# A change to a kernel

A Trainium2 kernel in raw Bass. Each change is traced through the code before it is run; then its result is given, and at the end why.

## The inputs

From the reference program:

~~~python
kernel_name = 'mk_macaron_d2_jaxref_r8_16af80'
~~~

The reference program's inputs, by name, type and shape:

~~~text
L0_attn_x: float32 [4, 1024, 128]
L0_attn_Wqkv: float32 [384, 128]
L0_attn_Wout: float32 [128, 128]
L0_attn_bout: float32 [128]
L0_ffn_router_w: float32 [8, 128]
L0_ffn_expert_bias: float32 [8]
L0_ffn_w1: float32 [8, 256, 128]
L0_ffn_w3: float32 [8, 256, 128]
L0_ffn_w2: float32 [8, 128, 256]
L0_ffn_sw1: float32 [2, 256, 128]
L0_ffn_sw3: float32 [2, 256, 128]
L0_ffn_sw2: float32 [2, 128, 256]
L1_attn_in_proj_weight: float32 [3072, 128]
L1_attn_in_proj_bias: float32 [3072]
L1_attn_out_proj_weight: float32 [128, 1024]
L1_attn_out_proj_bias: float32 [128]
L1_ffn_w_gate: float32 [352, 128]
L1_ffn_w_up: float32 [352, 128]
L1_ffn_w_down: float32 [128, 352]
~~~

## The kernel

This version passes the check below. Parts that the changes do not touch are left out, as marked.

~~~python
import concourse.bass as bass
from concourse import mybir
from contextlib import ExitStack
F32 = mybir.dt.float32
F32R = mybir.dt.float32r
ALU = mybir.AluOpType
ACT = mybir.ActivationFunctionType
AX = mybir.AxisListType
P = 128
D = 128
NT = 32
QT = 4
W = QT * P
NW = NT // QT
EPS = 1e-5
SEQ1, PER = 4, 16
class Scope:
# ... lines 18 to 42 left out
    def sb(self, name, shape, dt=F32):
        return self.stack.enter_context(self.nc.sbuf_tensor(f"{self.name}_{name}", shape, dt))
    def ps(self, name, shape, dt=F32):
        return self.stack.enter_context(self.nc.psum_tensor(f"{self.name}_{name}", shape, dt))
# ... lines 47 to 49 left out
def need(engine, sem, n):
    if not isinstance(n, int) or n > 0:
        engine.wait_ge(sem, n)
# ... lines 53 to 67 left out
        last = nc.vector.bn_aggr(mv[:, 2 * k:2 * k + 2], stats[:, 6 * k:6 * k + 6])
# ... lines 69 to 103 left out
E_ROUTED, E_SHARED, HID = 8, 2, 256
E_ALL = E_ROUTED + E_SHARED
GU = 2 * HID
HC = HID // P
BIG = 3.0e38
TOKENS = NT * P
LIST_TILES = NT + E_ROUTED - 1
SLOT_TILES = 2 * LIST_TILES
SLOTS = SLOT_TILES * P
# ... lines 113 to 119 stand in the diff
        self.nc, self.d = nc, C["dram"]
        self.wh, self.wl = (s.sb(n, [P, E_ALL * GU], F32R) for n in ("wh", "wl"))
        self.w2 = s.sb("w2", [P, E_ALL * HC * D])
        self.rw, self.rb = s.sb("rw", [P, 32]), s.sb("rb", [P, E_ROUTED])
def keep_busy(nc, C, bank, n):
    for _ in range(n):
        nc.tensor.matmul(bank, C["identb"][:, :], C["after_query"][:, :], start=True, stop=True, skip_group_check=True)
def moe_stage(nc, C, name, Wt, turn, fp4=None):
    X, ident, xh, xl, rank = C["X"], C["ident"], C["xh"], C["xl"], C["rank"]
    wh, wl, w2, d = Wt.wh, Wt.wl, Wt.w2, C["dram"]
    y_dram, xs_dram = C["y_dram"], C["xs_dram"][turn]
    sent1, sent2, y_sent = C["sent1"], C["sent2"], C["y_sent"]
    SENT = 16 * NT * (turn + 1)
    uses = lambda u: len(range(u, QUADS, RING))
    tiles_of = lambda q: min(QT, SLOT_TILES - q * QT)
    held = lambda u: sum(tiles_of(q) for q in range(u, QUADS, RING))
    landed = lambda u, n: 16 * (turn * held(u) + min(QT * n, held(u)))
    NCHUNK = E_SHARED * HC
    ND = NW * NCHUNK
    COUNT2, GATES_AT = 6, 6
    with Scope(nc, name) as s:
        XN = s.sb("XN", [P, NT, ROW + 2])
# ... lines 142 to 155 stand in the diff
        own = s.sb("own", [1, SLOT_TILES], mybir.dt.int32)
        dest = s.sb("dest", [P, 2, NT], mybir.dt.int32)
        ones = s.sb("ones", [P, P])
        sg = [s.sb(f"sg{u}", [P, W]) for u in range(2)]
        h = [s.sb(f"h{u}", [P, W]) for u in range(2)]
        hT = [s.sb(f"hT{u}", [P, 2, HC, P]) for u in range(2)]
        xt = sg + h
        yT = s.sb("yT", [P, W])
        score_rows = [yT[:, :], hT[0][:, :, :, :].rearrange("p u c k -> p (u c k)")]
        router_zeroed, scores_kept, scores_turned = s.sem("router_zeroed"), s.sem("scores_kept"), s.sem("scores_turned")
        xq = [s.sb(f"xq{u}", [P, QT, ROW]) for u in range(RING)]
# ... lines 167 to 172 stand in the diff
        AHEAD = 3
        row_bank = lambda w: (tp[0][:, :], tp[1][:, :], gu[0][:, 0, :], gu[0][:, 1, :])[w % (AHEAD + 1)]
        score_bank = lambda half: gu[1][:, half, :]
        turned_scores = (pm, po)
        warm_table = s.sb("warm_table", [P, 1])
        PIECES, HIGH_AT, LOW_AT = 4, (9, 10, 11, 12), (15, 17, 19, 21)
        piece = lambda i: slice(i * E_ROUTED * GU // PIECES, (i + 1) * E_ROUTED * GU // PIECES)
# ... lines 180 to 182 left out
        w_high, w_low = s.sem("w_high"), s.sem("w_low")
# ... lines 184 to 186 left out
        rstep, gap_ready, exp_ready, gates_ready, counted, summed, owners_ready, dest_ready = (
            s.sem(x) for x in ("rstep", "gap_ready", "exp_ready", "gates_ready", "counted", "summed", "owners_ready", "dest_ready"))
        ones_set, tagged = s.sem("ones_set"), s.sem("tagged")
        gate_ready, up_ready, silu_ready, h_ready, h_used, yT_ready, y_turned, x_updated = (
            s.sem(x) for x in ("gate_ready", "up_ready", "silu_ready", "h_ready", "h_used", "yT_ready", "y_turned", "x_updated"))
        xq_loaded = [s.sem(f"xq_loaded{u}") for u in range(RING)]
        q_turned, q_high, q_low, gu_ready, q_silu, q_h, h_turned, hT_kept, yq_ready, yq_kept = (
            s.sem(x) for x in ("q_turned", "q_high", "q_low", "gu_ready", "q_silu", "q_h", "h_turned", "hT_kept", "yq_ready", "yq_kept"))
        PARTS = 4
        back = [[s.sem(f"back{k}{u}") for u in range(PARTS)] for k in range(2)]
        first_added, added = s.sem("first_added"), s.sem("added")
        LAST_FIRST = (LIST_TILES - 1) // QT
        ADD_FIRST, BACK_AT = 30, LAST_FIRST + RING
# ... lines 200 to 205 stand in the diff
            fwb = fw[:, :].rearrange("p (n b) -> p n b", b=BLK)
            fy, fm = (raw[:, u * NB * BLK:(u + 1) * NB * BLK].rearrange("p (n b) -> p n b", b=BLK) for u in range(2))
            fam, fsc, frs = (tot[:, :, :].rearrange("p e t -> p (e t)")[:, i * NB:(i + 1) * NB] for i in range(3))
            f_loaded, f_step, f_turned = s.sem("f_loaded"), s.sem("f_step"), s.sem("f_turned")
            F_FIRST, F_STEPS = 10, 8
        g_of, up_of = (lambda i: gu[0][:, i, :]), (lambda i: gu[1][:, i, :])
        with nc.Block() as block:
            @block.sync
            def _(sp):
                nr = E_ROUTED * GU
                sp.wait_ge(router_zeroed, 1)
                sp.dma_start(Wt.rw[:, 0:E_ROUTED], d["router_w"]).then_inc(router_loaded, 16)
                sp.dma_start(Wt.rb[:, :], d["router_b"].to_broadcast([P, E_ROUTED])).then_inc(router_loaded, 16)
                sp.dma_start(raw[:, nr:], d["sgu"]).then_inc(sgu_loaded, 16)
                sp.dma_start(raw[:, 0:nr], d["gu"]).then_inc(gu_loaded, 16)
# ... lines 221 to 223 left out
                sp.dma_start(w2[:, E_ROUTED * HC * D:], d["sw2"]).then_inc(w2_loaded, 16)
                sp.dma_start(w2[:, 0:E_ROUTED * HC * D], d["w2"]).then_inc(w2_loaded, 16)
                sp.dma_start(xs_dram, d["c_pad"]).then_inc(padded, 16)
                def load_back(k, parts=range(PARTS)):
                    for part in parts:
                        c = slice(part * NT * D // PARTS, (part + 1) * NT * D // PARTS)
                        sp.dma_start(YB[k][:, c], y_dram[k * TOKENS:(k + 1) * TOKENS, :].rearrange("(p t) c -> p (t c)", p=P)[:, c]).then_inc(back[k][part], 16)
                if fp4:
                    sp.wait_ge(w_low, 1 + PIECES)
# ... lines 233 to 236 left out
                            sp.dma_start(fw[0:k, o:o + P], d[n][a:a + k, :]).then_inc(f_loaded, 16)
                    sp.dma_start(fw[:, 6 * P:], d["w_down"]).then_inc(f_loaded, 16)
                sp.wait_ge(sent1, SENT)
                for q in range(QUADS):
                    if q == LIST_TILES // QT:
                        sp.wait_ge(sent2, SENT)
                    if q >= RING:
                        sp.wait_ge(y_sent[q % RING], landed(q % RING, q // RING))
                    if BACK_AT <= q < BACK_AT + PARTS:
                        if q == BACK_AT:
                            sp.wait_ge(y_sent[LAST_FIRST % RING], landed(LAST_FIRST % RING, LAST_FIRST // RING + 1))
                        load_back(0, (q - BACK_AT,))
                    rows_of = xs_dram[q * W:q * W + tiles_of(q) * P, :]
                    sp.dma_start(xq[q % RING][:, 0:tiles_of(q), :], rows_of.rearrange("(j p) c -> p j c", p=P)).then_inc(xq_loaded[q % RING], 16)
                for u in range(RING):
                    sp.wait_ge(y_sent[u], landed(u, uses(u)))
                if fp4:
                    sp.wait_ge(f_step, 1 + F_STEPS)
                load_back(1)
            @block.gpsimd
            def _(pool):
                g_ = nc.gpsimd
                I32 = mybir.dt.int32
                def send(k, sent):
                    for t in range(NT):
                        g_.indirect_dma_start(xs_dram, bass.IndirectOffsetOnAxis(dest[:, k, t:t + 1], 0), XN[:, t, 2 - XO[k]:2 - XO[k] + ROW], None).then_inc(sent, 16)
                        g_.tensor_copy(rest[:, :], ids[:, 0, :]).then_inc(rested, 1)
# ... lines 264 to 267 left out
                g_.tensor_copy(XN[:, :, D + 2:D + 3].bitcast(I32), ids[:, 0, :].unsqueeze(2)).then_inc(tagged, 1)
                g_.memset(XN[:, :, D + 3:D + 4], 1.0).then_inc(tagged, 1)
                g_.tensor_copy(XN[:, :, 0:1].bitcast(I32), ids[:, 1, :].unsqueeze(2)).then_inc(tagged, 1)
# ... lines 271 to 273 left out
                pool.wait_ge(dest_ready, 1)
# ... lines 275 to 278 left out
                pool.wait_ge(dest_ready, 2)
                send(1, sent2)
                for j in range(SLOT_TILES):
                    q = j // QT
                    pool.wait_ge(yq_kept, j + 1)
                    pool.wait_ge(xq_loaded[q % RING], 16 * (q // RING + 1))
                    g_.indirect_dma_start(y_dram, bass.IndirectOffsetOnAxis(xq[q % RING][:, j % QT, TAG[list_of(j)]:TAG[list_of(j)] + 1].bitcast(I32), 0),
                                          yq[q % RING][:, j % QT, :], None).then_inc(y_sent[q % RING], 16)
# ... lines 287 to 292 stand in the diff
                    o = e * GU + c * P
                    xw = slice(w * W, (w + 1) * W)
                    need(pe, silu_ready, n - 1)
                    for wt, xv, a, b in ((wh, xh, True, False), (wh, xl, False, False), (wl, xh, False, True)):
                        last = mm(g_of(n % 2), wt[:, o:o + P], xv[:, xw], start=a, stop=b)
                    last.then_inc(gate_ready, 1)
                    need(pe, h_ready, n - 1)
                    for wt, xv, a, b in ((wh, xh, True, False), (wh, xl, False, False), (wl, xh, False, True)):
                        last = mm(up_of(n % 2), wt[:, o + HID:o + HID + P], xv[:, xw], start=a, stop=b)
                    last.then_inc(up_ready, 1)
                def shared_down(n):
                    w, i = n // NCHUNK, n % NCHUNK
                    pe.wait_ge(h_ready, n + 1)
# ... lines 306 to 308 left out
                    mm(po[:, :], w2[:, o:o + D], h[n % 2][:, :], start=(i == 0), stop=(i == NCHUNK - 1)).then_inc(h_used, 1)
                def shared_turn(w):
                    pe.wait_ge(yT_ready, w + 1)
# ... lines 312 to 320 left out
                for w in range(-AHEAD, NW):
                    if w == 0:
                        pe.wait_ge(router_loaded, 32)
                    if w >= 0:
                        pe.wait_ge(copied, w + 1)
                        g = 32 * (w % QT)
                        mm(score_bank(w // QT)[g:g + 32, :], Wt.rw[:, :], xt[w % (AHEAD + 1)][:, :], start=True, stop=True).then_inc(routed, 1)
                    if w + AHEAD < NW:
                        need(pe, low_ready, w)
                        for j in range(QT):
                            t = (w + AHEAD) * QT + j
                            pe.wait_ge(xn_ready, t + 1)
                            last = nc.tensor.transpose(row_bank(w + AHEAD)[:, j * P:(j + 1) * P], XN[:, t, 2:2 + D], ident[:, :])
                        last.then_inc(xt_in_psum, 1)
                    if w == QT + 1:
                        turn_scores(0)
                turn_scores(1)
                pe.wait_ge(low_ready, NW)
                pe.wait_ge(w_low, 1)
                pe.wait_ge(w2_loaded, 32)
# ... lines 341 to 346 stand in the diff
                    if n in (0, COUNT2):
                        k = 1 if n else 0
                        pe.wait_ge(counted, k + 1)
                        pe.wait_ge(ones_set, 1)
                        pe.wait_ge(tables_loaded, 64)
                        cv = (one1, one2)[k][:, :, :].rearrange("p t e -> p (t e)")
                        mm(pm[:, 0:NT * 8], ones[:, :], cv, start=True, stop=True, skip_group_check=True)
# ... lines 354 to 408 stand in the diff
                        turn_rows(r // 2 + 2)
                    if r + 2 < PAIRS:
                        es[r + 2] = experts(r + 2)
                        gate_up(r + 2, es[r + 2])
                    down(r, es.pop(r))
                if fp4:
                    pe.wait_ge(f_step, 1 + F_STEPS)
                    pe.wait_ge(hT_kept, PAIRS)
                    pe.wait_ge(q_low, QUADS)
                    pe.wait_ge(q_h, PAIRS)
                    for bank, i in ((tp[0], 0), (pm, 1)):
                        for c, (a, k) in enumerate(IC):
                            o = (3 * i + c) * P
                            nc.tensor.transpose(bank[:, a:a + k], fw[0:k, o:o + P], ident[0:k, 0:k])
# ... lines 423 to 427 left out
            def _(act):
                a = nc.scalar
                a.activation(warm_table[:, :], ident[:, 0:1], ACT.Sqrt)
                act.wait_ge(var_ready, 1)
                a.activation(std[:, :], tmp[:, 0:NT], ACT.Sqrt).then_inc(std_ready, 1)
                for w in range(NW):
                    act.wait_ge(xt_in_psum, w + 1)
                    need(act, routed, w - AHEAD)
                    a.activation(xt[w % (AHEAD + 1)][:, :], row_bank(w), ACT.Copy).then_inc(copied, 1)
                    a.activation(xh[:, w * W:(w + 1) * W], row_bank(w), ACT.Copy).then_inc(high_ready, 1)
                    if w in (QT, NW - 1):
                        half = w // QT if w == NW - 1 else 0
                        act.wait_ge(routed, QT * (half + 1))
                        a.activation(score_rows[half], score_bank(half), ACT.Copy).then_inc(scores_kept, 1)
                    if w == 3:
# ... lines 443 to 448 stand in the diff
                        act.wait_ge(gap_ready, 1)
                        a.activation(ex[:, :], dif[:, :], ACT.Exp).then_inc(exp_ready, 1)
                    act.wait_ge(gate_ready, n + 1)
                    need(act, h_ready, n - 1)
                    a.activation(sg[n % 2][:, :], g_of(n % 2), ACT.Silu).then_inc(silu_ready, 1)
                    if n in HIGH_AT:
                        act.wait_ge(gu_loaded, 16)
                        c = piece(HIGH_AT.index(n))
                        a.activation(wh[:, c], raw[:, c], ACT.Copy).then_inc(w_high, 1)
                    if n % NCHUNK == 0 and n:
                        w = n // NCHUNK - 1
# ... lines 460 to 489 stand in the diff
                        high(r // 2 + 2)
                    if r + 2 < PAIRS:
                        silu(r + 2)
                    for u in range(2):
                        keep(2 * r + u)
            @block.vector
            def _(dve):
# ... lines 497 to 501 left out
                def normalise(w):
                    for j in range(QT):
                        t = w * QT + j
                        v.tensor_scalar(XN[:, t, 2:2 + D], X[:, t * D:(t + 1) * D], mv[:, 2 * t:2 * t + 1], rstd[:, t:t + 1],
                                        ALU.subtract, ALU.mult).then_inc(xn_ready, 1)
                def rest(w):
                    dve.wait_ge(high_ready, w + 1)
                    v.tensor_tensor(xl[:, w * W:(w + 1) * W], row_bank(w), xh[:, w * W:(w + 1) * W].bitcast(F32), ALU.subtract).then_inc(low_ready, 1)
                def shared_hidden(n):
                    dve.wait_ge(silu_ready, n + 1)
                    dve.wait_ge(up_ready, n + 1)
                    need(dve, h_used, n - 1)
                    v.tensor_tensor(h[n % 2][:, :], sg[n % 2][:, :], up_of(n % 2), ALU.mult).then_inc(h_ready, 1)
                def add_back(w):
                    dve.wait_ge(y_turned, w + 1)
                    xw = X[:, w * W:(w + 1) * W]
                    v.scalar_tensor_tensor(xw, tp[0][:, :], 0.5, xw, ALU.mult, ALU.add).then_inc(x_updated, 1)
                def low_weights(c, k):
                    dve.wait_ge(w_high, k)
                    v.tensor_tensor(wl[:, c], raw[:, c], wh[:, c].bitcast(F32), ALU.subtract).then_inc(w_low, 1)
                for w in range(AHEAD):
                    normalise(w)
                for w in range(NW):
                    rest(w)
                    if w + AHEAD < NW:
# ... lines 527 to 532 stand in the diff
                    st.done(v.tensor_tensor(eq[:, :, :], src[:, :, :], wide(m), ALU.is_equal))
                    st.done(v.tensor_tensor(eq[:, :, :], eq[:, :, :], rankv, ALU.mult))
                    st.done(v.tensor_reduce(r1[:, :], eq[:, :, :], AX.X, ALU.max))
                    v.tensor_tensor(one[:, :, :], eq[:, :, :], wide(r1), ALU.is_equal).then_inc(counted, 1)
                    dve.wait_ge(counted, k + 1)
                def order(k, hidden_at):
                    dve.wait_ge(summed, k + 1)
                    st.done(v.tensor_copy(tot[:, :, :], pm[:, 0:NT * 8].rearrange("p (t e) -> p e t", e=8)))
                    st.done(v.tensor_tensor_scan(incl[:, :], restart[:, :], tot[:, :, :].rearrange("p e t -> p (e t)"), 0.0, ALU.mult, ALU.add))
                    iv = incl[:, :].rearrange("p (e t) -> p e t", e=8)
                    st.count(v.tensor_tensor(pos[:, :, :], iv, tot[:, :, :], ALU.subtract))
# ... lines 544 to 551 left out
                def position(one, p, k):
                    st.done(v.tensor_tensor(one[:, :, :], one[:, :, :], pos[:, :, :].rearrange("p e t -> p t e"), ALU.mult))
                    st.done(v.tensor_reduce(p[:, :], one[:, :, :], AX.X, ALU.add))
                    v.tensor_scalar(dest[:, k, :], p[:, :], float(k * LIST_TILES * P), None, ALU.add).then_inc(dest_ready, 1)
                def owners(k, hidden_at):
# ... lines 557 to 560 left out
                    v.tensor_scalar(own[:, k * LIST_TILES:(k + 1) * LIST_TILES], owner[:, :], float(E_ROUTED - 1), None, ALU.min).then_inc(owners_ready, 1)
# ... lines 562 to 577 left out
                v.tensor_tensor(dif[:, :], m2[:, :], m1[:, :], ALU.subtract).then_inc(gap_ready, 1)
# ... lines 579 to 582 left out
                position(one2, p2, 1)
# ... lines 584 to 587 left out
                shared_hidden(9)
                owners(1, 10)
                add_back(1)
                for n in range(11, ND):
                    shared_hidden(n)
                    if n % NCHUNK == 2:
# ... lines 594 to 611 stand in the diff
                    v.tensor_copy(hT[r % 2][:, :, :, :].rearrange("p u c k -> p (u c k)"), pm[:, :]).then_inc(hT_kept, 1)
                def quantise_weights(n):
                    dve.wait_ge(f_step, 1 + n)
                    U = mybir.dt.uint32
                    if n == 0:
                        dve.wait_ge(f_loaded, 7 * 16)
# ... lines 618 to 623 left out
                        v.scalar_tensor_tensor(fy, fwb, JUST_BELOW, over_block(frs[:, :]), ALU.mult, ALU.mult).then_inc(f_step, 1)
                    if n == 4:
                        v.tensor_scalar(fm.bitcast(U), fy.bitcast(U), TOP_BITS, BESIDE, ALU.bitwise_and, ALU.bitwise_or).then_inc(f_step, 1)
                    if n == 5:
                        v.scalar_tensor_tensor(fy, fm, MAGIC, fy, ALU.max, ALU.add).then_inc(f_step, 1)
                    if n == 6:
# ... lines 630 to 639 stand in the diff
                        low(r // 2 + 2)
                    if r + 2 < PAIRS:
                        hidden(r + 2)
                    if fp4 and F_FIRST <= r < F_FIRST + F_STEPS:
                        quantise_weights(r - F_FIRST)
                    if ADD_FIRST <= r < ADD_FIRST + NT // QT:
                        i = r - ADD_FIRST
                        dve.wait_ge(back[0][i * QT * PARTS // NT], 16)
                        for t in range(i * QT, (i + 1) * QT):
                            c = slice(t * D, (t + 1) * D)
                            v.scalar_tensor_tensor(X[:, c], YB[0][:, c], g1[:, t:t + 1], X[:, c], ALU.mult, ALU.add).then_inc(first_added, 1)
                if fp4:
                    dve.wait_ge(f_turned, 1)
                    for part, bank in enumerate((tp[0], pm)):
                        v.tensor_copy(fp4.wguT[:, :, part, :], bank[:, 0:INNER].rearrange("p (c k) -> p c k", c=2))
                    v.tensor_copy(fp4.wdT[:, :], gu[0][:, 0, 0:3 * D]).then_inc(f_step, 1)
# ... lines 656 to 684 left out
HALF = INNER // 2
# ... lines 686 to 689 left out
NU = CH1 * NW
# ... lines 691 to 694 left out
def tail_stage(nc, C, name, Wt, out):
    X, ident, mask16, stats, d = C["X"], C["ident"], C["mask16"], C["stats"], C["dram"]
    wguT, wdT = Wt.wguT, Wt.wdT
    AHEAD = 12
# ... lines 699 to 716 left out
    L_S, L_TURN, L_PV, L_OUT = 1, 11, 12, 14
    spare = lambda T: T < AHEAD - 1 or T >= AHEAD + NU + L_PV
    HIGH_AT, LOW_AT = {1: 0, 3: 1, 4: 2}, {4: (0, 1), 5: (2, 3), 6: (4, 5), 7: (6, 7), 8: (8,), 9: (9,)}
    U = mybir.dt.uint32
    with Scope(nc, name) as s:
# ... lines 722 to 727 left out
        sg = [s.sb(f"sg{u}", [P, HALF]) for u in range(2)]
        xT, hT = s.sb("xT", [P, TP2 * P]), s.sb("hT", [P, TP2 * 3 * P])
        wh, wl, raw = s.sb("wh", [P, 3 * INNER1], F32R), s.sb("wl", [P, 3 * INNER1], F32R), s.sb("raw", [P, 3 * INNER1])
# ... lines 731 to 737 left out
        pm = [s.sb(f"pm{u}", [P, 8, SEQ1, PER]) for u in range(2)]
# ... lines 739 to 746 left out
        x_turned, xT_kept, gated, silu_ready, h_ready, h_turned, hT_kept, down_ready, x_updated = (
            s.sem(x) for x in ("x_turned", "xT_kept", "gated", "silu_ready", "h_ready", "h_turned", "hT_kept", "down_ready", "x_updated"))
# ... lines 749 to 758 left out
        with nc.Block() as block:
            @block.sync
            def _(sp):
# ... lines 762 to 768 left out
                for p in range(NP2):
                    c = slice(p * TP2 * D, (p + 1) * TP2 * D)
                    sp.wait_ge(x_updated, NTH[SECOND[p]] + 1)
# ... lines 772 to 774 left out
            def _(pe):
                mm = nc.tensor.matmul
# ... lines 777 to 803 left out
                def gate_up(n, j, c):
                    i, bank = 4 * NTH[n] + 2 * j + c, gate_bank(n, j, c)
                    pe.wait_ge(xT_kept, NTH[n] + 1)
                    free(kept_gup if bank is gup else kept4, h_ready, i + 1)
                    mm(bank[:, 0:INNER], xT[:, j * P:(j + 1) * P], wguT[:, c, :, :].rearrange("p a k -> p (a k)"), start=True, stop=True).then_inc(gated, 1)
                def turn_h(n, j):
# ... lines 810 to 816 left out
                    last.then_inc(h_turned, 1)
                def down(n):
                    k = NTH[n]
                    pe.wait_ge(hT_kept, 2 * k + 2)
                    free(kept_tf, x_updated, k + 1)
                    for j in range(TP2):
                        for c in range(3):
                            last = mm(tf[:, j * D:(j + 1) * D], hT[:, (3 * j + c) * P:(3 * j + c + 1) * P], wdT[:, c * D:(c + 1) * D],
                                      start=(c == 0), stop=(c == 2))
                    last.then_inc(down_ready, 1)
                def turn_rows(w):
                    pe.wait_ge(rows_ready, QT * (w + 1))
                    free(kept4, xl_ready, w + 1)
                    for j in range(QT):
                        last = nc.tensor.transpose(p4[:, j * P:(j + 1) * P], xn[:, j * P:(j + 1) * P], ident[:, :])
                    last.then_inc(rows_turned, 1)
                def queries(i):
# ... lines 834 to 838 left out
                    split3(p4[:, :], slice(r * P, (r + 1) * P), xh[:, xs], xl[:, xs]).then_inc(q_ready, 1)
                def keys(i):
# ... lines 841 to 843 left out
                    split3(p5[:, :], slice(INNER1 + r * P, INNER1 + (r + 1) * P), xh[:, xs], xl[:, xs]).then_inc(k_ready, 1)
# ... lines 845 to 862 left out
                def values(j):
# ... lines 864 to 867 left out
                    split3_rows(p5[:, :], slice(c0, c0 + 512), xh[:, x:x + P], xl[:, x:x + P]).then_inc(v_ready, 1)
# ... lines 869 to 921 left out
            def _(act):
                a_ = nc.scalar
                def normalise(n):
# ... lines 925 to 929 left out
                    for j in range(TP2):
                        t = p * TP2 + j
                        a_.activation(xf[:, j * D:(j + 1) * D], X[:, t * D:(t + 1) * D], ACT.Identity,
                                      bias=shift[:, t:t + 1], scale=rstd[:, t:t + 1]).then_inc(xn_ready, 1)
                def keep_x(n):
# ... lines 935 to 937 left out
                    a_.activation(xT[:, :], tf[:, 0:TP2 * P], ACT.Copy).then_inc(xT_kept, 1)
                def silu(n, j, c):
                    i = 4 * NTH[n] + 2 * j + c
                    act.wait_ge(gated, i + 1)
                    need(act, h_ready, i - 1)
                    a_.activation(sg[i % 2][:, :], gate_bank(n, j, c)[:, 0:HALF], ACT.Silu).then_inc(silu_ready, 1)
                def keep_h(n, j):
                    k = NTH[n]
                    act.wait_ge(h_turned, 2 * k + j + 1)
                    need(act, down_ready, k)
                    a_.activation(hT[:, j * 3 * P:(j + 1) * 3 * P], turn_bank(n, j)[:, 0:3 * P], ACT.Copy).then_inc(hT_kept, 1)
# ... lines 949 to 958 left out
                def keep_weights(j):
                    act.wait_ge(t_ready, j + 1)
                    need(act, pv_ready, j - 1)
                    a_.activation(pt[j % 2][:, :], p4[:, :], ACT.Copy).then_inc(t_kept, 1)
# ... lines 963 to 970 left out
                def keep_weighted(j):
                    act.wait_ge(pv_ready, j + 1)
                    need(act, o_done, j // 2)
                    a_.activation(ab[j % 2][:, :].rearrange("p (a c) -> p a c", a=2), pA[:, :, 0:256], ACT.Copy).then_inc(a_kept, 1)
                def high_rows(w):
                    act.wait_ge(rows_turned, w + 1)
                    a_.activation(xh[:, w * W:(w + 1) * W], p4[:, :], ACT.Copy).then_inc(xh_ready, 1)
# ... lines 978 to 980 left out
                for T in TICKS:
                    n, i, even = T // 2, T - AHEAD, T % 2 == 0
                    if T in HIGH_AT:
# ... lines 984 to 986 left out
                        a_.activation(wh[:, c], raw[:, c], ACT.Copy).then_inc(high_done, 1)
# ... lines 988 to 996 left out
                    if i % CH1 == 1 and i < NU + CH1 and i > CH1:
                        w = i // CH1 - 1
                        act.wait_ge(shifted, w + 1)
                        a_.activation(Ec[:, :, :], Dc[:, :, :], ACT.Exp, scale=DH1 ** -0.5).then_inc(exp_done, 1)
# ... lines 1001 to 1017 left out
            def _(dve):
# ... lines 1019 to 1044 left out
                def quantise(n, step):
# ... lines 1046 to 1052 left out
                    if step == 0:
                        if x:
                            dve.wait_ge(xn_ready, TP2 * (NTH[n] + 1))
                        if h:
                            dve.wait_ge(h_ready, 4 * (NTH[n - 2] + 1))
# ... lines 1058 to 1074 left out
                def product(n, j, c):
                    i = 4 * NTH[n] + 2 * j + c
                    dve.wait_ge(silu_ready, i + 1)
                    hf = src[n % 2][:, 0:HB, :].rearrange("p n b -> p (n b)")
                    o = j * INNER + c * HALF
                    v.tensor_tensor(hf[:, o:o + HALF], sg[i % 2][:, :], gate_bank(n, j, c)[:, HALF:INNER], ALU.mult).then_inc(h_ready, 1)
                def add_back(n):
# ... lines 1082 to 1084 left out
                    v.scalar_tensor_tensor(xs, tf[:, 0:TP2 * D], 0.5, xs, ALU.mult, ALU.add).then_inc(x_updated, 1)
# ... lines 1086 to 1095 left out
                def subtract_maximum(w):
# ... lines 1097 to 1100 left out
                    v.tensor_tensor(Dc[:, :, :], Cc[:, :, :], wide(mx), ALU.subtract).then_inc(shifted, 1)
# ... lines 1102 to 1114 left out
                def centre_rows(w):
                    need(dve, rows_turned, w)
                    dve.wait_ge(scaled, chain_of(QT * w, 1) + 1)
                    for j in range(QT):
                        t = w * QT + j
                        v.tensor_scalar(xn[:, j * P:(j + 1) * P], X[:, t * D:(t + 1) * D], mv[:, 2 * t:2 * t + 1], rstd[:, t:t + 1],
                                        ALU.subtract, ALU.mult).then_inc(rows_ready, 1)
                def low_rows(w):
                    dve.wait_ge(xh_ready, w + 1)
                    c = slice(w * W, (w + 1) * W)
                    v.tensor_tensor(xl[:, c], p4[:, :], xh[:, c].bitcast(F32), ALU.subtract).then_inc(xl_ready, 1)
                for T in TICKS:
# ... lines 1127 to 1162 left out
                    if T in NORM_AT:
                        w = NORM_AT[T]
                        dve.wait_ge(x_updated, NTH[FIRST[2 * w + 1]] + 1)
# ... lines 1166 to 1173 left out
            def _(pool):
# ... lines 1175 to 1207 left out
                def low_weights(r):
# ... lines 1209 to 1213 left out
                    g_.tensor_tensor(piece(wl), piece(raw), piece(wh).bitcast(F32), ALU.subtract).then_inc(wl_ready, 1)
# ... lines 1215 to 1253 left out
        self.n, self.wh, self.wl = n, s.sb("wh", [P, n], F32R), s.sb("wl", [P, n], F32R)
def attention0_stage(nc, C, name, Wt):
    X, ident, identb, xh, xl = C["X"], C["ident"], C["identb"], C["xh"], C["xl"]
    after_query, identr, rows, headmask = C["after_query"], C["identr"], C["rows"], C["headmask"]
    NG = G0 * BATCH0
    d, wh, wl = C["dram"], Wt.wh, Wt.wl
    with Scope(nc, name) as s:
# ... lines 1261 to 1264 left out
        RING = 3
# ... lines 1266 to 1269 left out
        high = s.sb("high", [P, 512], F32R)
# ... lines 1271 to 1278 left out
        xn, tp, pv = [Pr[u][:, 0, :] for u in range(2)], [pS[0][:, u * 512:(u + 1) * 512] for u in range(2)], pS[0][:, 0:512]
        loaded, wo_loaded, w_high, w_low, ones_set, biased = (s.sem(x) for x in ("loaded", "wo_loaded", "w_high", "w_low", "ones_set", "biased"))
# ... lines 1281 to 1310 left out
        USES, MAXIMUM, EXPONENTIAL = [], 0, 1
# ... lines 1312 to 1330 left out
        with nc.Block() as block:
            @block.sync
            def _(sp):
                sp.dma_start(raw, d["qkv_w"]).then_inc(loaded, 16)
                sp.dma_start(bo, d["bout"].to_broadcast([P, D])).then_inc(bo_loaded, 16)
                def spread_keys(G, c, done):
                    for h in range(4):
                        r = slice(32 * h, 32 * h + 32)
                        sp.dma_start(KM[G % 2][r, h % 2, c].bitcast(F32), QK[G % RING][r, c].bitcast(F32)).then_inc(done, 16)
# ... lines 1340 to 1377 left out
            def _(pe):
                mm = nc.tensor.matmul
# ... lines 1380 to 1386 left out
                def turn_rows(w):
                    need(pe, xl_ready, w - 1)
                    for j in range(QT):
                        pe.wait_ge(xn_ready, w * QT + j + 1)
                        last = nc.tensor.transpose(tp[w % 2][:, j * P:(j + 1) * P], xn[w % 2][:, j * P:(j + 1) * P], ident[:, :])
                    last.then_inc(xt_in_psum, 1)
# ... lines 1393 to 1400 left out
                def buffer_free(kind, G, n):
# ... lines 1402 to 1404 left out
                    if u == 0:
                        pe.wait_ge(v_kept, NW)
                        pe.wait_ge(split_done, 8)
                    if u >= 3:
                        before, g, k = USES[u - 3]
# ... lines 1410 to 1515 left out
                for w in range(NW):
                    turn_rows(w)
                    keep_busy(nc, C, pS[1][:, 0:512], 2)
                    if w in (4, 5):
                        pe.wait_ge(w_low, 1)
# ... lines 1521 to 1523 left out
                pe.wait_ge(xl_ready, NW)
# ... lines 1525 to 1561 left out
            def _(act):
                a = nc.scalar
                def keep_high(G, i, k):
                    need(act, proj_done, 4 * G + k + 1)
                    need(act, split_done, 4 * G + k)
                    a.activation(high[:, :], bank(G, i), ACT.Identity, bias=rows[:, 1 - i // 2:2 - i // 2]).then_inc(high_done, 1)
                def keep_maximum(G, half):
                    need(act, m_turned, 2 * G + half + 1)
                    need(act, q_masked[half], 128 * G)
                    a.activation(mT[half][:, :], pX[:, :], ACT.Copy).then_inc(m_kept, 1)
                def keep_output(G, half):
                    need(act, pv_done, NJ * G + (NJ if half else 4))
                    need(act, o_turned, 2 * G + half)
                    a.activation(oT[:, :], pO[:, :], ACT.Copy).then_inc(o_kept, 1)
                def keep_batch(sv, half):
                    need(act, fin_turned, 2 * sv + half + 1)
                    a.activation(aT[:, :].rearrange("p (n s b) -> p s n b", s=BATCH0, b=PER)[:, sv:sv + 1, half * 32:half * 32 + 32, :],
                                 pX[:, :].rearrange("p (a n b) -> p a n b", a=1, b=PER), ACT.Copy).then_inc(fin_kept, 1)
                def exponentials(G, e):
# ... lines 1581 to 1584 left out
                    a.activation(Pr[j % 4][:, :, q * P:(q + width) * P], heads(G, EXPONENTIAL, e)[:, :, 0:width * P],
                                 ACT.Exp, scale=DH0 ** -0.5).then_inc(exp_done, 1)
# ... lines 1587 to 1602 left out
                def high_rows(w):
                    act.wait_ge(xt_in_psum, w + 1)
                    a.activation(columns(xh, w), source(tp[w % 2]), ACT.Copy).then_inc(xh_ready, 1)
                def keep_values(w):
                    act.wait_ge(v_ready, w + 1)
                    act.wait_ge(ones_set, 1)
                    a.activation(V[:, :, :, :].rearrange("p (s k) h c -> p s k h c", k=KT)[:, :, w, :, 0:DH0],
                                 pv.rearrange("p (s h c) -> p s h c", s=BATCH0, c=DH0), ACT.Copy).then_inc(v_kept, 1)
# ... lines 1611 to 1613 left out
                a.activation(KM[0][:, 1, :], ident[:, 0:1].to_broadcast([P, SEQ0]), ACT.Copy, scale=0.0).then_inc(km_zeroed, 1)
                for w in range(NW):
                    high_rows(w)
                    if w == 1:
                        act.wait_ge(loaded, 16)
                        a.activation(wh[:, :], raw, ACT.Copy).then_inc(w_high, 1)
# ... lines 1620 to 1638 left out
            def _(dve):
# ... lines 1640 to 1657 left out
                def maximum(G, half):
# ... lines 1659 to 1665 left out
                    v.tensor_tensor(mw[:, t, :, 25], m[:, t, :], mw[:, t, :, 24].bitcast(F32), ALU.subtract).then_inc(m_wide, 1)
# ... lines 1667 to 1696 left out
                def normalise(w):
                    need(dve, xt_in_psum, w - 1)
                    for j in range(QT):
                        t = w * QT + j
                        v.tensor_scalar(xn[w % 2][:, j * P:(j + 1) * P], X[:, t * D:(t + 1) * D], mv[:, 2 * t:2 * t + 1], rstd[:, t:t + 1],
                                        ALU.subtract, ALU.mult).then_inc(xn_ready, 1)
                def low_rows(w):
                    dve.wait_ge(xh_ready, w + 1)
                    v.tensor_tensor(columns(xl, w), source(tp[w % 2]), columns(xh, w).bitcast(F32), ALU.subtract).then_inc(xl_ready, 1)
# ... lines 1706 to 1763 left out
def build(nc, d, out):
    with Scope(nc, "k") as s:
        BF16 = mybir.dt.bfloat16
        X = s.sb("X", [P, NT * D])
        C = dict(X=X, stats=s.sb("stats", [P, NT * 6]), ident=s.sb("ident", [P, P]), rank=s.sb("rank", [P, E_ROUTED]),
# ... lines 1769 to 1773 left out
        C["y_sent"] = [s.sem(f"y_sent{u}") for u in range(RING)]
        C["y_dram"] = nc.dram_tensor("slot_results", [2 * TOKENS + SLOTS, D], F32).ap()
# ... lines 1776 to 1811 left out
def kernel(**inputs):
# ... lines 1813 to 1817 left out
    gate_up = lambda w1, w3: c(np.stack([w1, w3], 1).transpose(3, 0, 1, 2).reshape(D, -1))
    down = lambda w: c(w.reshape(-1, D, HID // P, P).transpose(3, 0, 2, 1).reshape(P, -1))
# ... lines 1820 to 1828 left out
    after = np.where(p[None] > p[:, None], NEG, 0.0).astype(np.float32)
# ... lines 1830 to 1858 left out
~~~

## The check

Each version is built for the chip and then run in the instruction-level simulator with its race detector on. The run must end, and the outputs must be finite and agree with the reference within bounds. A version can fail by a data race, a semaphore race, a deadlock, NaN or inf, wrong values, a read of memory that it has not written, or a refusal by the build. The simulator fills memory that was never written with NaN and refuses most reads of bytes that still belong to an earlier tile. The race detector takes semaphore waits and drains, with what follows from them, as order. Queue order serves between TensorE's matmuls and transposes, except in the row-tile case below; on another engine it does not order a compute instruction's write after an earlier compute instruction's read, whatever the distance. It also counts as data races, when nothing orders them, two engines on one PSUM bank and 32-partition quadrant, reads included; two matmuls from different row tiles of one tiling mode into one bank and quadrant; and two Pool instructions in which different Q7 cores both read or both write the same 16 partitions, the cores being counted from each operand's start partition. A wait on an engine's compute instruction covers its earlier compute instructions. Most reads of SBUF or PSUM bytes last written under another tensor's name are refused, padding included.

## Change 1, to the kernel above

~~~diff
--- before.py
+++ after.py
@@ -113,7 +113,7 @@
 ROW = D + 2
 QUADS = -(-SLOT_TILES // QT)
 PAIRS = SLOT_TILES // 2
-RING = 6
+RING = 8
 ROUND = 2.0 ** 23
 class MoeWeights:
     def __init__(self, nc, C, s):
@@ -142,14 +142,12 @@
         XO, TAG = (0, 2), (D, 0)
         list_of = lambda j: j // LIST_TILES
         rest, rested = s.sb("rest", [P, NT]), s.sem("rested")
-        before, slot_ids = s.sb("before", [P, P]), s.sb("slot_ids", [1, LIST_TILES])
-        ids, restart = s.sb("ids", [P, 2, NT]), s.sb("restart", [P, E_ROUTED * NT])
+        slot_ids = s.sb("slot_ids", [1, LIST_TILES])
+        ids = s.sb("ids", [P, 2, NT])
         raw = s.sb("raw", [P, E_ALL * GU])
         mv = s.sb("mv", [P, NT * 2])
         std, rstd, tmp = s.sb("std", [P, NT]), s.sb("rstd", [P, NT]), s.sb("tmp", [P, 2 * NT])
-        L, eq, L2 = s.sb("L", [P, NT, 8]), s.sb("eq", [P, NT, 8]), s.sb("L2", [P, NT, 8])
-        one1, one2 = s.sb("one1", [P, NT, 8]), s.sb("one2", [P, NT, 8])
-        tot, incl, pos = s.sb("tot", [P, 8, NT]), s.sb("incl", [P, 8 * NT]), s.sb("pos", [P, 8, NT])
+        tot = s.sb("tot", [P, 8, NT])
         m1, m2, r1, dif, ex, den, g1, g2, p1, p2 = (s.sb(n, [P, NT]) for n in ("m1", "m2", "r1", "dif", "ex", "den", "g1", "g2", "p1", "p2"))
         tiles, cum, base = s.sb("tiles", [P, 8]), s.sb("cum", [P, 8]), s.sb("base", [P, 8])
         below, owner = s.sb("below", [1, LIST_TILES, 8]), s.sb("owner", [1, LIST_TILES])
@@ -167,6 +165,10 @@
         xqh = [s.sb(f"xqh{u}", [P, W], F32R) for u in range(2)]
         xql = [s.sb(f"xql{u}", [P, W], F32R) for u in range(2)]
         yq = [s.sb(f"yq{u}", [P, QT, D]) for u in range(RING)]
+        spare = lambda i: yq[i // 2][:, 2 * (i % 2):2 * (i % 2) + 2, :].rearrange("p j c -> p (j c)")
+        by_tile, by_expert = (lambda i: spare(i).rearrange("p (t e) -> p t e", e=8)), (lambda i: spare(i).rearrange("p (e t) -> p e t", e=8))
+        L, eq, L2, one1, one2 = (by_tile(i) for i in range(8, 13))
+        incl, pos, restart, before = spare(13), by_expert(14), spare(7), spare(15)[:, 0:P]
         gu = [s.ps(f"gu{u}", [P, 2, 512]) for u in range(2)]
         tp = [s.ps(f"tp{u}", [P, 512]) for u in range(2)]
         pm, po = s.ps("pm", [P, 512]), s.ps("po", [P, 512])
@@ -200,6 +202,8 @@
         YB = [XN[:, :, :].rearrange("p t c -> p (t c)")[:, 0:NT * D], raw[:, 0:NT * D]]
         wide = lambda t: t[:, :].unsqueeze(2).to_broadcast([P, NT, 8])
         results = [po, tp[1]]
+        TURN_AT = (25, 27)
+        turned = lambda q: (pm, tp[1], tp[0])[min(q, 2)]
         if fp4:
             NB = (2 * 3 * P + INNER) // BLK
             fw = s.sb("fw", [P, NB * BLK])
@@ -287,6 +291,52 @@
             @block.tensor
             def _(pe):
                 mm = nc.tensor.matmul
+                def turn_rows(q):
+                    pe.wait_ge(xq_loaded[q % RING], 16 * (q // RING + 1))
+                    if q == 0:
+                        pe.wait_ge(dest_ready, 2)
+                    if q == 2:
+                        pe.wait_ge(x_updated, NW)
+                    if q > 2:
+                        pe.wait_ge(q_low, q)
+                    for j in range(tiles_of(q)):
+                        o = XO[list_of(q * QT + j)]
+                        last = nc.tensor.transpose(turned(q)[:, j * P:(j + 1) * P], xq[q % RING][:, j, o:o + D], ident[:, :])
+                    last.then_inc(q_turned, 1)
+                def gate_up(r, es):
+                    q = r // 2
+                    pe.wait_ge(q_low, q + 1)
+                    if r == 0:
+                        pe.wait_ge(silu_ready, ND)
+                        pe.wait_ge(w_low, 1 + PIECES)
+                    if r == 1:
+                        pe.wait_ge(h_ready, ND)
+                    need(pe, q_h, r - 1)
+                    for u in range(2):
+                        c = slice((2 * (r % 2) + u) * P, (2 * (r % 2) + u + 1) * P)
+                        for xv, wt, a, b in ((xqh, wh, True, False), (xql, wh, False, False), (xqh, wl, False, True)):
+                            last = mm(gu[r % 2][:, u, :], xv[q % 2][:, c], wt[:, bass.ds(es[u] * GU, GU)], start=a, stop=b)
+                    last.then_inc(gu_ready, 1)
+                def turn_hidden(r):
+                    pe.wait_ge(q_h, r + 1)
+                    need(pe, hT_kept, r)
+                    for u in range(2):
+                        for c in range(HC):
+                            o = (u * HC + c) * P
+                            last = nc.tensor.transpose(pm[:, o:o + P], h[r % 2][:, o:o + P], ident[:, :])
+                    last.then_inc(h_turned, 1)
+                def down(r, es):
+                    pe.wait_ge(hT_kept, r + 1)
+                    if r == 0:
+                        pe.wait_ge(yT_ready, NW)
+                    need(pe, yq_kept, 2 * (r - 1))
+                    for u in range(2):
+                        o = u * P
+                        for c in range(HC):
+                            last = mm(results[r % 2][:, o:o + P], hT[r % 2][:, u, c, :], w2[:, bass.ds(es[u] * (HC * D) + c * D, D)], start=(c == 0), stop=(c == HC - 1), skip_group_check=True)
+                    last.then_inc(yq_ready, 1)
+                def experts(r):
+                    return [pe.value_load(own[0:1, 2 * r + u:2 * r + u + 1], min_val=0, max_val=E_ROUTED - 1) for u in range(2)]
                 def shared_gate_up(n):
                     w, i = n // NCHUNK, n % NCHUNK
                     e, c = E_ROUTED + i // HC, i % HC
@@ -341,6 +391,8 @@
                 shared_gate_up(0)
                 shared_gate_up(1)
                 for n in range(ND):
+                    if n == ND - 1:
+                        gate_up(0, es[0])
                     shared_down(n)
                     if n + 2 < ND:
                         shared_gate_up(n + 2)
@@ -354,55 +406,13 @@
                         mm(pm[:, NT * 8:2 * NT * 8], before[:, :], cv, start=True, stop=True, skip_group_check=True).then_inc(summed, 1)
                     if n % NCHUNK == 0 and n:
                         shared_turn(n // NCHUNK - 1)
+                    if n in TURN_AT:
+                        turn_rows(TURN_AT.index(n))
+                    if n == ND - 2:
+                        pe.wait_ge(owners_ready, 2)
+                        es = {r: experts(r) for r in range(2)}
+                gate_up(1, es[1])
                 shared_turn(NW - 1)
-                def turn_rows(q):
-                    pe.wait_ge(xq_loaded[q % RING], 16 * (q // RING + 1))
-                    if q < 2:
-                        pe.wait_ge(x_updated, NW)
-                    need(pe, q_low, q)
-                    for j in range(tiles_of(q)):
-                        o = XO[list_of(q * QT + j)]
-                        last = nc.tensor.transpose(tp[0][:, j * P:(j + 1) * P], xq[q % RING][:, j, o:o + D], ident[:, :])
-                    last.then_inc(q_turned, 1)
-                def gate_up(r, es):
-                    q = r // 2
-                    pe.wait_ge(q_low, q + 1)
-                    if r < 2:
-                        pe.wait_ge(h_ready, ND)
-                        pe.wait_ge(w_low, 1 + PIECES)
-                    need(pe, q_h, r - 1)
-                    for u in range(2):
-                        c = slice((2 * (r % 2) + u) * P, (2 * (r % 2) + u + 1) * P)
-                        for xv, wt, a, b in ((xqh, wh, True, False), (xql, wh, False, False), (xqh, wl, False, True)):
-                            last = mm(gu[r % 2][:, u, :], xv[q % 2][:, c], wt[:, bass.ds(es[u] * GU, GU)], start=a, stop=b)
-                    last.then_inc(gu_ready, 1)
-                def turn_hidden(r):
-                    pe.wait_ge(q_h, r + 1)
-                    need(pe, hT_kept, r)
-                    for u in range(2):
-                        for c in range(HC):
-                            o = (u * HC + c) * P
-                            last = nc.tensor.transpose(pm[:, o:o + P], h[r % 2][:, o:o + P], ident[:, :])
-                    last.then_inc(h_turned, 1)
-                def down(r, es):
-                    pe.wait_ge(hT_kept, r + 1)
-                    if r == 0:
-                        pe.wait_ge(yT_ready, NW)
-                    need(pe, yq_kept, 2 * (r - 1))
-                    for u in range(2):
-                        o = u * P
-                        for c in range(HC):
-                            last = mm(results[r % 2][:, o:o + P], hT[r % 2][:, u, c, :], w2[:, bass.ds(es[u] * (HC * D) + c * D, D)], start=(c == 0), stop=(c == HC - 1), skip_group_check=True)
-                    last.then_inc(yq_ready, 1)
-                def experts(r):
-                    return [pe.value_load(own[0:1, 2 * r + u:2 * r + u + 1], min_val=0, max_val=E_ROUTED - 1) for u in range(2)]
-                pe.wait_ge(owners_ready, 2)
-                turn_rows(0)
-                turn_rows(1)
-                es = {0: experts(0)}
-                gate_up(0, es[0])
-                es[1] = experts(1)
-                gate_up(1, es[1])
                 for r in range(PAIRS):
                     turn_hidden(r)
                     if r % 2 == 0 and r // 2 + 2 < QUADS:
@@ -443,6 +453,24 @@
                         act.wait_ge(sgu_loaded, 16)
                         c = slice(E_ROUTED * GU, E_ALL * GU)
                         a.activation(wh[:, c], raw[:, c], ACT.Copy).then_inc(w_high, 1)
+                def high(q):
+                    act.wait_ge(q_turned, q + 1)
+                    need(act, gu_ready, 2 * (q - 2) + 2)
+                    a.activation(xqh[q % 2][:, 0:tiles_of(q) * P], turned(q)[:, 0:tiles_of(q) * P], ACT.Copy).then_inc(q_high, 1)
+                def silu(r):
+                    act.wait_ge(gu_ready, r + 1)
+                    if r < 2:
+                        act.wait_ge(h_ready, ND - 1 + r)
+                    need(act, q_h, r - 1)
+                    a.activation(sg[r % 2][:, :].rearrange("p (u c) -> p u c", u=2), gu[r % 2][:, :, 0:HID], ACT.Silu).then_inc(q_silu, 1)
+                def keep(j):
+                    q = j // QT
+                    r = j // 2
+                    act.wait_ge(yq_ready, r + 1)
+                    if j % QT == 0:
+                        need(act, y_sent[q % RING], landed(q % RING, q // RING))
+                    a.activation(yq[q % RING][:, j % QT, :], results[r % 2][:, (j % 2) * P:(j % 2 + 1) * P], ACT.Copy,
+                                 scale=xq[q % RING][:, j % QT, TAG[list_of(j)] + 1:TAG[list_of(j)] + 2]).then_inc(yq_kept, 1)
                 act.wait_ge(routed, NW)
                 for n in range(ND):
                     if n == GATES_AT:
@@ -460,30 +488,12 @@
                         act.wait_ge(h_used, NCHUNK * (w + 1))
                         need(act, y_turned, w)
                         a.activation(yT[:, :], po[:, :], ACT.Copy).then_inc(yT_ready, 1)
+                    if n - 2 in TURN_AT:
+                        high(TURN_AT.index(n - 2))
+                silu(0)
                 act.wait_ge(h_used, ND)
                 act.wait_ge(y_turned, NW - 1)
                 a.activation(yT[:, :], po[:, :], ACT.Copy).then_inc(yT_ready, 1)
-                def high(q):
-                    act.wait_ge(q_turned, q + 1)
-                    need(act, gu_ready, 2 * (q - 2) + 2)
-                    a.activation(xqh[q % 2][:, 0:tiles_of(q) * P], tp[0][:, 0:tiles_of(q) * P], ACT.Copy).then_inc(q_high, 1)
-                def silu(r):
-                    act.wait_ge(gu_ready, r + 1)
-                    if r < 2:
-                        act.wait_ge(h_ready, ND)
-                    need(act, q_h, r - 1)
-                    a.activation(sg[r % 2][:, :].rearrange("p (u c) -> p u c", u=2), gu[r % 2][:, :, 0:HID], ACT.Silu).then_inc(q_silu, 1)
-                def keep(j):
-                    q = j // QT
-                    r = j // 2
-                    act.wait_ge(yq_ready, r + 1)
-                    if j % QT == 0:
-                        need(act, y_sent[q % RING], landed(q % RING, q // RING))
-                    a.activation(yq[q % RING][:, j % QT, :], results[r % 2][:, (j % 2) * P:(j % 2 + 1) * P], ACT.Copy,
-                                 scale=xq[q % RING][:, j % QT, TAG[list_of(j)] + 1:TAG[list_of(j)] + 2]).then_inc(yq_kept, 1)
-                high(0)
-                high(1)
-                silu(0)
                 silu(1)
                 for r in range(PAIRS):
                     if r % 2 == 0 and r // 2 + 2 < QUADS:
@@ -527,6 +537,17 @@
                         normalise(w + AHEAD)
                     if w == 5:
                         low_weights(slice(E_ROUTED * GU, E_ALL * GU), 1)
+                def low(q):
+                    dve.wait_ge(q_high, q + 1)
+                    c = slice(0, tiles_of(q) * P)
+                    v.tensor_tensor(xql[q % 2][:, c], turned(q)[:, c], xqh[q % 2][:, c].bitcast(F32), ALU.subtract).then_inc(q_low, 1)
+                def hidden(r):
+                    dve.wait_ge(q_silu, r + 1)
+                    if r < 2:
+                        dve.wait_ge(h_used, ND - 1 + r)
+                    need(dve, h_turned, r - 1)
+                    v.tensor_tensor(h[r % 2][:, :].rearrange("p (u c) -> p u c", u=2), sg[r % 2][:, :].rearrange("p (u c) -> p u c", u=2),
+                                    gu[r % 2][:, :, HID:GU], ALU.mult).then_inc(q_h, 1)
                 rankv = rank[:, :].unsqueeze(1).to_broadcast([P, NT, 8])
                 def largest(src, m, one, k):
                     st.done(v.tensor_reduce(m[:, :], src[:, :, :], AX.X, ALU.max))
@@ -594,18 +615,11 @@
                         add_back(n // NCHUNK - 1)
                     if n in LOW_AT:
                         low_weights(piece(LOW_AT.index(n)), 2 + LOW_AT.index(n))
+                    if n - 2 in TURN_AT:
+                        low(TURN_AT.index(n - 2))
+                hidden(0)
                 add_back(NW - 1)
-                def low(q):
-                    dve.wait_ge(q_high, q + 1)
-                    c = slice(0, tiles_of(q) * P)
-                    v.tensor_tensor(xql[q % 2][:, c], tp[0][:, c], xqh[q % 2][:, c].bitcast(F32), ALU.subtract).then_inc(q_low, 1)
-                def hidden(r):
-                    dve.wait_ge(q_silu, r + 1)
-                    if r < 2:
-                        dve.wait_ge(h_used, ND)
-                    need(dve, h_turned, r - 1)
-                    v.tensor_tensor(h[r % 2][:, :].rearrange("p (u c) -> p u c", u=2), sg[r % 2][:, :].rearrange("p (u c) -> p u c", u=2),
-                                    gu[r % 2][:, :, HID:GU], ALU.mult).then_inc(q_h, 1)
+                hidden(1)
                 def keep_hidden(r):
                     dve.wait_ge(h_turned, r + 1)
                     need(dve, yq_ready, r - 1)
@@ -630,10 +644,6 @@
                         v.scalar_tensor_tensor(fy, fm, MAGIC, fy, ALU.max, ALU.subtract).then_inc(f_step, 1)
                     if n == 7:
                         v.scalar_tensor_tensor(fwb, fy, -1.0, over_block(fsc[:, :]), ALU.mult, ALU.mult).then_inc(f_step, 1)
-                low(0)
-                low(1)
-                hidden(0)
-                hidden(1)
                 for r in range(PAIRS):
                     keep_hidden(r)
                     if r % 2 == 0 and r // 2 + 2 < QUADS:
~~~

### Trace

1. The hunks, in order.
 - `RING` 6 → 8: the ring length of `xq`, `yq`, `xq_loaded` and `y_sent`, and every constant built from it.
 - `before`, `restart`, `L`, `eq`, `L2`, `one1`, `one2`, `incl` and `pos` lose their own tensors.
 - They return as views of `yq[3]` to `yq[7]` through `spare(i)`.
 - `TURN_AT = (25, 27)` is new, and `turned(q)` maps to `pm`, `tp[1]`, then `tp[0]`.
 - PE: the expert helpers move up. `turn_rows(0)` and `turn_rows(1)` run at n=25 and n=27, `experts` loads at n=30, and `gate_up(0)` before `shared_down(31)`. `gate_up(1)` comes after the loop.
 - ACT: `high(0)` and `high(1)` run at n=27 and n=29, `silu(0)` before the last `yT` copy. The `h_ready` wait becomes `ND - 1 + r`.
 - DVE: `low` runs at n=27 and n=29, `hidden(0)` before `add_back(NW - 1)`, `hidden(1)` after it. The `h_used` wait becomes `ND - 1 + r`.

2. Sizes. `LIST_TILES` = 32+8-1 = 39, `SLOT_TILES` = 78, `QUADS` = 20, `PAIRS` = 39, with the last quad holding 2 tiles. `NCHUNK` = 4, `NW` = 8, `ND` = 32. Per partition, two more `xq` slots (2 × 2080 bytes) and two more `yq` slots (2 × 2048) add 8256 bytes. Eight removed 1024-byte tensors and `before` at 512 free 8704. The stage shrinks, so space is no concern.

3. Do the aliases overlap? `spare(8..15)` are the halves of `yq[4]` to `yq[7]`, one each: `L`, `eq`, `L2`, `one1`, `one2`, `incl`, `pos`, `before`. `restart` is the second half of `yq[3]`. Each half is 256 floats, which matches 32×8, so they are disjoint. The tensor's name is `yq{u}` on both sides of each use. The first `keep` into them is j=14 (`yq[3][:,2]`). It stands behind `yq_ready`, whose PE chain passes `dest_ready` 2, `owners_ready` 2 and later `hT_kept` from DVE. Those waits cover the routing arithmetic and PE's reads of `before`. The writers of `restart` and `before` are in lines left out.

4. PSUM for the early turns. Can `turn_rows(0)` overwrite counts in `pm`? It waits `dest_ready` 2. The second `position` consumes `pos`, which `order(1)` built from `pm`; the printed waits put it after that DVE work. `turn_rows(1)` uses `tp[1]`, last used as a row bank; PE passed `low_ready` NW before the shared loop. `turn_rows(2)` moves to `tp[0]` after `x_updated` 8, which covers `add_back(7)`. `turn_hidden(0)` rewrites `pm` after `gate_up(0)` waited `q_low` 1, hence after `low(0)` read it. `down(1)` writes `tp[1]` after `gate_up(2)` waited `q_low` 2. These accesses are ordered.

5. Early gate banks. `gate_up(0)` at n=31 writes `gu[0]`, which holds only shared gates; `silu_ready` 32 closes their reads. `gate_up(1)` writes `gu[1]` and waits `h_ready` 32, closing the last `up_of` read. `silu(0)` overwrites `sg[0]`, last read by `shared_hidden(30)`: `h_ready` 31 matches. `hidden(0)` overwrites `h[0]`, last read by `shared_down(30)`: `h_used` 31 matches. For index 1 both counts are 32. The decremented waits fit their buffers.

6. Does the new order lock the engines at the end of the shared loop? At n=31 PE needs `silu_ready` 32, and the gate for 31 was issued at n=29. That activation needs `h_ready` 30, which needs `h_used` 28, already issued. `low(0)` at DVE n=27 needs `high(0)`, which needs the turn that PE issued at n=25. `hidden(0)` needs `gu_ready` 1 and `h_used` 31, both available before `shared_turn(7)`. No cycle appears here.

7. The ring constants. The unchanged line `ADD_FIRST, BACK_AT = 30, LAST_FIRST + RING` has `LAST_FIRST` = 38 // 4 = 9. Formerly `BACK_AT` was 15, and now it is 17. The SP loop is `for q in range(QUADS)` with `if BACK_AT <= q < BACK_AT + PARTS`, then `load_back(0, (q - BACK_AT,))`. Does it still load all four parts? Before, q = 15, 16, 17, 18 gave parts 0, 1, 2, 3. Now the range is 17 to 20, but q ends at 19: q=17 gives part 0, q=18 part 1, q=19 part 2. Part 3 would need q=20, which does not exist.

8. Is part 3 loaded elsewhere? `load_back` is local to the sync block. After the loop the only other printed call is `load_back(1)`, which increments `back[1][...]`. The loop and its tail stand printed in full. So `back[0][3]` stays at 0.

9. Who waits on it? DVE: `if ADD_FIRST <= r < ADD_FIRST + NT // QT` covers r = 30 to 37. The wait is `dve.wait_ge(back[0][i * QT * PARTS // NT], 16)`, with index i·16 // 32 = i // 2. For r=30 and 31 it is part 0, for r=34 part 2, and for r=36 (i=6) part 3. That r is below `PAIRS` = 39. DVE therefore stops at r=36 on a semaphore that nobody raises.

10. Do the others stop too? `keep_hidden(37)` is never reached, so PE's `down(37)` waits `hT_kept` 38 for ever. ACT then lacks `yq_ready` 38, Pool lacks `yq_kept`, and SP's final `y_sent` waits are not met. The skill's hang page names an unsatisfiable semaphore wait as a usual cause of a hang.

11. Remaining ring counts. At q=8 SP waits `y_sent[0]` for `landed(0,1)`, i.e. 64 in the first turn, raised by tiles 0 to 3. At q=17 it waits `landed(1,2)`, i.e. 128, covered by quads 1 and 9. Neither blocks, as Pool feeds them from earlier tiles.

12. Weighing. The early turns, moved buffers and shifted counts close on printed waits. The missing fourth part is arithmetic on printed constants and occurs on every schedule, in the first MoE turn. The forecast is a hang with DVE waiting on `back[0][3]`; an earlier race is only a residual possibility through lines left out.

Verdict before the run: it deadlocks (chance of passing: 2 in 100).

### Result

The version deadlocked.

~~~text
DeadlockException: Deadlock detected!
simulate(): machine quiescent with 11 timeline(s) still parked — deadlock:
  Core 0: DVE is stuck at I-5725 (TensorScalarPtr, kernel.py:660): m1_back03 (Sem175) is 0 and must be >= 16. Nothing found on this core adds to it under that name.
  Core 0: PL is stuck at I-918 (EventSemaphore, just before kernel.py:289): m1_yq_kept (Sem171) is 74 and must be >= 75. ACT I-5078 (Activation, kernel.py:472) would add 1, but ACT is stuck at it; 3 more instructions would add to it.
  Core 0: PE is stuck at I-4511 (EventSemaphore, just before kernel.py:336): m1_hT_kept (Sem169) is 37 and must be >= 38. DVE I-5731 (TensorCopy, kernel.py:626) would add 1, but comes 5 instructions after I-5725, where DVE is stuck; 1 more instruction would add to it.
  Core 0: SP is stuck at I-204 (EventSemaphore, just before kernel.py:234): k_y_sent2 (Sem104) is 160 and must be >= 192. PL I-921 (DMACopy, kernel.py:289) would add 16, but comes 2 instructions after I-918, where PL is stuck; 13 more instructions w
~~~

## Trying a fix

Steps 7 to 9 found this fault: DVE's line names m1_back03, which is 0 and must be >= 16. `BACK_AT` must be 16 for four parts within `QUADS`. `QUADS - PARTS` supplies it and keeps `RING` 8; the explicit `LAST_FIRST` wait still covers quad 9.

~~~diff
--- before.py
+++ after.py
@@ -199,5 +199,5 @@
         first_added, added = s.sem("first_added"), s.sem("added")
         LAST_FIRST = (LIST_TILES - 1) // QT
-        ADD_FIRST, BACK_AT = 30, LAST_FIRST + RING
+        ADD_FIRST, BACK_AT = 30, QUADS - PARTS
         YB = [XN[:, :, :].rearrange("p t c -> p (t c)")[:, 0:NT * D], raw[:, 0:NT * D]]
         wide = lambda t: t[:, :].unsqueeze(2).to_broadcast([P, NT, 8])
~~~

Parts 0 to 3 now load at q=16 to 19. By q=16 the ring waits cover quads 0 to 8, and the explicit wait for `landed(1, 2)` adds quad 9, so every first-list result has landed. Quads through 15 are already queued for loading, so that wait closes no cycle. Space is unchanged. The remaining risk is a fault after r=36 or in the second turn, which the hang hid; a pass is likely. Chance of passing: 88 in 100.

The patched version passed the check.

The patched version passed; it was not run on a chip. It cures the fault: all four `back[0]` increments now execute. It gives up an overlap, since quad 16's load now waits for quad 9, where the ring alone asks for quad 8. The cause's "`BACK_AT` must be 16 for four parts within `QUADS`" is too strong: with one part per quad, `QUADS` only demands at most 16; the ring wait at q=16 covers quad 8's results. With a larger `RING`, the ring waits alone would not reach quad 8 by q=16.

## Why change 1 failed

Every `wait_ge` for a count above 0 needs an increment that executes. One part per quad therefore demands `BACK_AT + PARTS <= QUADS`. With `RING` at 6, the start at 15 met this bound with room.

A chip would hang too: the Trainium skill's page "Debugging Trainium Hangs" lists unsatisfiable semaphore waits among kernel-level causes (not run).

The trace in hindsight. The forecast of a hang was right. Steps 7 and 9 decided it and hold: one ran the quad loop against the new start, the other found the waiter. Step 8's conclusion that nothing else loads part 3 is borne out by the message's "Nothing found on this core adds to it under that name".

Step 3 left the writers of `restart` and `before` open, and step 4's call of `order(1)` stands in left-out lines. The patched version passed with the aliases and early turns unchanged, which settles those doubts for the check.

To carry over. When a change alters a constant such as a ring's length, recompute every constant derived from it, such as a loop trip at which work is started, and check that the last such trip still lies inside the loop and that each semaphore waited on is still raised.
